# A change to a kernel

A Trainium2 kernel in raw Bass. Each change is traced through the code before it is run; then its result is given, and at the end why.

## The inputs

The reference program's inputs, by name, type and shape:

~~~text
L0_attn_x: float32 [2, 1024, 128]
L0_attn_Wq: float32 [128, 128]
L0_attn_bq: float32 [128]
L0_attn_Wk: float32 [128, 128]
L0_attn_bk: float32 [128]
L0_attn_Wv: float32 [128, 128]
L0_attn_bv: float32 [128]
L0_attn_Wo: float32 [128, 128]
L0_attn_bo: float32 [128]
L0_ffn_Wr: float32 [8, 128]
L0_ffn_br: float32 [8]
L0_ffn_W1: float32 [8, 512, 128]
L0_ffn_b1: float32 [8, 512]
L0_ffn_W2: float32 [8, 128, 512]
L0_ffn_b2: float32 [8, 128]
L1_attn_Wq: float32 [128, 128]
L1_attn_bq: float32 [128]
L1_attn_Wk: float32 [128, 128]
L1_attn_bk: float32 [128]
L1_attn_Wv: float32 [128, 128]
L1_attn_bv: float32 [128]
L1_attn_Wo: float32 [128, 128]
L1_attn_bo: float32 [128]
L1_ffn_Wg: float32 [128, 8]
L1_ffn_W1: float32 [8, 128, 512]
L1_ffn_b1: float32 [8, 512]
L1_ffn_W2: float32 [8, 512, 128]
L1_ffn_b2: float32 [8, 128]
L1_ffn_Ws1: float32 [128, 512]
L1_ffn_bs1: float32 [512]
L1_ffn_Ws2: float32 [512, 128]
L1_ffn_bs2: float32 [128]
~~~

## The kernel

This version passes the check below. Parts that the changes do not touch are left out, as marked.

~~~python
import numpy as np
import concourse.bass as bass
from concourse import mybir
FP32 = mybir.dt.float32
BF16 = mybir.dt.bfloat16
ALU = mybir.AluOpType
ACT = mybir.ActivationFunctionType
AX = mybir.AxisListType
ENG = mybir.EngineType
P = 128
B, S, D = 2, 1024, 128
T = B * S
NT = T // P
TPB = S // P
BANK = 512
NC = T // BANK
# ... lines 17 to 19 left out
H, HD = 16, 8
NEG = 10000.0
EPS = 1e-5
TOPK_EPS = 1e-9
SHARED = 0.1
# ... lines 25 to 30 stand in the diff
FIRST_HEAD = [(12, 0), (8, 4)]
LONG, SHORT = 0, 1
SHORT_REST = [64, 96]
STEPS = 4
NEAR_KEYS = 3 * P - min(SHORT_REST)
# ... lines 36 to 57 left out
def blocks_of(L):
    return (L + 1) * NT + E - 1
def groups_of(L):
    n = blocks_of(L)
    return [range(g, min(g + GROUP, n)) for g in range(0, n, GROUP)]
class Signal:
    def __init__(self, nc, name, step=1):
        self.sem = nc.alloc_semaphore(name)
        self.n = 0
        self.base = 0
        self.step = step
    def by(self, instruction):
        self.n += self.step
        instruction.then_inc(self.sem, self.step)
        return self.n
    def at(self, k):
        return self.base + k * self.step
# ... lines 75 to 95 left out
def build(nc, a, out):
# ... lines 97 to 104 left out
    ident = sb("ident", [P, P])
# ... lines 106 to 147 left out
    before = sb("before", [P, P], BF16)
# ... lines 149 to 160 left out
    routed_x = [nc.dram_tensor(f"routed_x{L}", [blocks_of(L) * P, D], FP32).ap() for L in range(2)]
    routed_y = [nc.dram_tensor(f"routed_y{L}", [blocks_of(L) * P, D], FP32).ap() for L in range(2)]
    rows = sb("rows", [P, 2, GROUP, D])
    rowsT = sb("rowsT", [P, 2, BANK])
    hidden = sb("hidden", [P, 3, FJ, P])
    y_rows = sb("y_rows", [P, 2, GROUP, D])
# ... lines 167 to 206 left out
    banks = [psum[:, n * BANK:(n + 1) * BANK] for n in range(8)]
    pairs = [psum[:, n * BANK:(n + 2) * BANK] for n in (2, 4, 0)]
    turned = psum[:, 6 * BANK:8 * BANK]
    def sig(name):
        return Signal(nc, name)
    def dma(name):
        return Signal(nc, name, 16)
    eps_made, ident_made, const_made, mask_made, zeros_made, counting_made, ones_made, pads_made = map(sig, (
        "eps_made", "ident_made", "const_made", "mask_made", "zeros_made", "counting_made", "ones_made", "pads_made"))
    x_in = [dma(f"x_in{c}") for c in range(NC)]
    ids_in, biases_in, guard_in, shared_in, stored_out = map(dma, ("ids_in", "biases_in", "guard_in", "shared_in", "stored_out"))
    qk_in, v_in, v_biases_in = dma("qk_in"), dma("v_in"), dma("v_biases_in")
    weights_in = [dma(f"weights_in{L}") for L in range(2)]
    experts_in = [dma(f"experts_in{L}") for L in range(2)]
    zeroed = [dma(f"zeroed{L}") for L in range(2)]
    scattered = [dma(f"scattered{L}") for L in range(2)]
    rows_in = [dma(f"rows_in{i}") for i in range(2)]
    y_stored = [dma(f"y_stored{i}") for i in range(2)]
    picked = [dma(f"picked{c}") for c in range(NC)]
    picked_of = [[dma(f"picked_of{c}_{k}") for k in range(2)] for c in range(NC)]
    dve_step, act_step, pool_step = sig("dve_step"), sig("act_step"), sig("pool_step")
    moments, std_made, normed, flipped, xnT_made = map(sig, ("moments", "std_made", "normed", "flipped", "xnT_made"))
    shifted, normed_act = sig("shifted"), sig("normed_act")
    bq0_ready, bq1_ready = sig("bq0_ready"), sig("bq1_ready")
    qk_multiplied, qk_made, v_multiplied, v_added, v_made = map(sig, (
        "qk_multiplied", "qk_made", "v_multiplied", "v_added", "v_made"))
    scored, max_made, exped, probs_flipped, probsT_made, valued, y_made, attn_multiplied, attn_read, attn_made = map(sig, (
        "scored", "max_made", "exped", "probs_flipped", "probsT_made", "valued", "y_made", "attn_multiplied",
# ... lines 235 to 242 stand in the diff
        "squared", "summed", "norms_read", "norms_flipped", "flag_made"))
    tops_made = sig("tops_made")
    v1_multiplied, v1_made, keys_made = sig("v1_multiplied"), sig("v1_made"), sig("keys_made")
    searched, found_read, rows_placed = map(sig, ("searched", "found_read", "rows_placed"))
    shared_up, shared_hidden, shared_down, shared_read = map(sig, ("shared_up", "shared_hidden", "shared_down", "shared_read"))
    s_done, p_made, pv_done, heads_read, merged_made, projected = map(sig, (
        "s_done", "p_made", "pv_done", "heads_read", "merged_made", "projected"))
    every = [tops_made, eps_made, ident_made, const_made, mask_made, zeros_made, counting_made, ones_made, pads_made, ids_in, biases_in,
# ... lines 251 to 257 stand in the diff
             projected]
    every += x_in + [qk_in, v_in, v_biases_in, shifted, normed_act] + weights_in + experts_in + zeroed + scattered + rows_in + y_stored + picked + sum(picked_of, [])
    N_WEIGHTS = [4, 16]
    N_PADS = 1 + 2 * (3 + B)
    def part(c):
        return slice(4 * c, 4 * c + 4)
    def cols(c):
        return slice(c * BANK, (c + 1) * BANK)
    def over_experts(col):
        return col[:, :].unsqueeze(2).to_broadcast([P, NT, E])
    def bias_of(L, i):
# ... lines 269 to 275 stand in the diff
    def projections_general():
        return [("q", c, half) for c in range(NC) for half in range(2)]
    def keys_of_step(A, b, half, j):
        if A.general:
            return kp_general[:, half, j // TPB, j % TPB * P:(j % TPB + 1) * P]
# ... lines 281 to 287 left out
    def in_values(values, parity, lo, hi):
        return values.rearrange("p (r q i) -> p r q i", q=2, i=SLOT)[:, :, parity, lo:hi]
# ... lines 290 to 309 left out
    BEHIND_AT = [{sum(tiles[0:i]): i for i in range(1, TPB) if tiles[i] > 0} for tiles in BEHIND_TILES]
# ... lines 311 to 317 left out
    def pool_scatter(L, parts, pace):
        for k in parts:
            gpsimd.wait_ge(placed.sem, placed.at(L + k + 1))
            for t in range(NT):
                pace(k * NT + t)
                scattered[L].by(gpsimd.indirect_dma_start(
                    out=routed_x[L][:, :], out_offset=bass.IndirectOffsetOnAxis(ap=slots_u[k][:, t:t + 1], axis=0),
                    in_=xn[:, t, :], in_offset=None))
    def pool_gather(L, k, tiles, n0, target, signal, pace):
        for i, t in enumerate(tiles):
# ... lines 328 to 331 left out
    def pool_keys(b):
        gpsimd.wait_ge(weights_in[1].sem, weights_in[1].at(N_WEIGHTS[1]))
# ... lines 334 to 336 left out
    def pool(A):
        eps_made.by(gpsimd.memset(eps[:, :], EPS))
        t = pool_step.by(gpsimd.memset(ident[:, :], 0.0))
        gpsimd.wait_ge(pool_step.sem, t)
        ident_made.by(gpsimd.affine_select(
            out=ident[:, :], in_=ident[:, :], compare_op=ALU.not_equal, fill=1.0, base=0,
# ... lines 343 to 375 left out
        gpsimd.wait_ge(normed.sem, normed.at(NC - 1))
        gpsimd.wait_ge(normed_act.sem, normed_act.at(1))
        gpsimd.wait_ge(zeroed[0].sem, zeroed[0].at(len(groups_of(0))))
        pool_scatter(0, [0], lambda n: pool_after_rows(0, n))
# ... lines 380 to 386 stand in the diff
        gpsimd.wait_ge(zeroed[1].sem, zeroed[1].at(len(groups_of(1))))
        if not A.general:
            pool_keys(0)
            pool_keys(1)
# ... lines 391 to 394 left out
        if A.general:
# ... lines 396 to 398 left out
            for half in range(2):
                for parity in range(2):
                    t = pads_made.by(gpsimd.memset(
                        sums_at[:, half, parity * TPB:(parity + 1) * TPB, :, parity * SLOT + HD], 1.0))
# ... lines 403 to 409 stand in the diff
                            no_pace if A.general else pool_after_step)
        if A.general:
            yield
            for _ in range(2 * B - 1):
                yield
    def sp_weights0():
        ld = weights_in[0]
# ... lines 417 to 420 left out
    def sp_layer1():
        ld = weights_in[1]
# ... lines 423 to 435 left out
        for i, name in enumerate(("bv", "bo")):
# ... lines 437 to 444 left out
        yield from sp_zero(1)
    def sp_experts(L):
        experts_in[L].by(sync.dma_start(w1_all[:, :, :], a[f"L{L}_W1"].rearrange("e d f -> d e f")))
        experts_in[L].by(sync.dma_start(w2_all[:, :, :, :].rearrange("p e j d -> p (e j) d"),
                                        a[f"L{L}_W2"].rearrange("e (j p) d -> p (e j) d", p=P)))
    def sp_zero(L):
        for group in groups_of(L):
            m = len(group)
            zeroed[L].by(sync.dma_start(
                routed_x[L][group[0] * P:(group[0] + m) * P, :].rearrange("(k p) d -> p k d", p=P),
                zeros[:, :].unsqueeze(1).to_broadcast([P, m, D])))
            yield
    def sp_routed(L, beside):
        groups = groups_of(L)
# ... lines 459 to 468 stand in the diff
        for g in range(len(groups)):
            if g + 2 < len(groups):
                load_rows(g + 2)
            for _ in range(3):
                next(beside, None)
            b0, m = groups[g][0], len(groups[g])
            sync.wait_ge(y_read.sem, y_read.at(blocks_before[L] + groups[g][-1] + 1))
            y_stored[g % 2].by(sync.dma_start(
                routed_y[L][b0 * P:(b0 + m) * P, :].rearrange("(k p) d -> p k d", p=P), y_rows[:, g % 2, 0:m, :]))
    def sp(A):
        x_dram = a["L0_attn_x"].rearrange("b (t p) d -> p (b t) d", p=P)
        for c in range(NC):
            x_in[c].by(sync.dma_start(x[:, part(c), :], x_dram[:, part(c), :]))
        ids_in.by(sync.dma_start(ids[:, :, :], a["ids"]))
        sync.wait_ge(zeros_made.sem, zeros_made.at(1))
        for _ in sp_zero(0):
# ... lines 485 to 489 left out
        for _ in later:
# ... lines 491 to 495 left out
        sync.wait_ge(down_done.sem, down_done.at(blocks_of(0)))
# ... lines 497 to 501 left out
        if A.general:
            for _ in range(2 * B + 1):
# ... lines 504 to 506 left out
        if in_parts(A, NC - 1):
            pieces[-1:] = [slice(NT - 4, NT - 2), slice(NT - 2, NT)]
        for n, tiles in enumerate(pieces):
# ... lines 510 to 512 left out
    def keep_busy(n):
        for _ in range(n):
            tensor.transpose(banks[7][:, 0:P], ident[:, :], ident[:, :])
    def pe_flip_xn(c, bank):
        for k in range(4):
            last = tensor.transpose(bank[:, k * P:(k + 1) * P], xn[:, 4 * c + k, :], ident[:, :])
# ... lines 519 to 524 left out
    def pe_counts(L, bank):
        n = E * NT
        flat = chosen[:, :, :].rearrange("p e t -> p (e t)")
        tensor.wait_ge(counting_made.sem, counting_made.at(2))
        tensor.wait_ge(ones_made.sem, ones_made.at(2))
        tensor.wait_ge(centred.sem, centred.at(L + 1))
# ... lines 531 to 555 stand in the diff
            for j in range(FJ):
                last = tensor.matmul(banks[2 + b % 2][:, j * P:(j + 1) * P], w1_block[:, b % 2, j * P:(j + 1) * P],
                                     rowsT[:, g % 2, k * P:(k + 1) * P], start=True, stop=True)
            up_done.by(last)
        def down(b):
            if b >= 4:
                tensor.wait_ge(y_read.sem, y_read.at(b0 + b - 3))
            tensor.wait_ge(hidden_made.sem, hidden_made.at(b0 + b + 1))
            for j in range(FJ):
                last = tensor.matmul(banks[4 + b % 4][:, 0:D], hidden[:, b % 3, j, :],
# ... lines 566 to 581 stand in the diff
            if b == n_blocks - 1:
                yield
            down(b)
    def halves(A, t):
        return [0, GROUP] if t % TPB >= TPB - 2 else [0]
    def halves_before(A, t):
        return sum(len(halves(A, i)) for i in range(t))
    def pe_l0_attention(A, b, beside):
# ... lines 590 to 599 left out
        def flip_probs(t):
# ... lines 601 to 603 left out
            for j in range(A.key_tiles(t - first)):
                if j in halves(A, t)[1:]:
                    probs_flipped.by(last)
                last = tensor.transpose(turned[:, j * P:(j + 1) * P], probs[:, t % 2, j * P:(j + 1) * P], ident[:, :])
            probs_flipped.by(last)
        def value(t):
# ... lines 610 to 612 left out
            for j in range(n):
                if j in halves(A, t):
                    tensor.wait_ge(probsT_made.sem, probsT_made.at(halves_before(A, t) + halves(A, t).index(j) + 1))
# ... lines 616 to 640 left out
    def pe_projections(A, jobs, n0, b):
        sums = [0 if b == 0 else 4]
        def sum_squares(behind):
            while sums[0] < behind:
# ... lines 645 to 647 left out
                if at < 4:
                    c, half = of * CPB + at // 2, at % 2
                    tensor.wait_ge(squared.sem, squared.at(4 * of + at + 1))
                    kind, window = 1 + half, slice(48, 80)
                else:
                    c = of * CPB + 5 - at
                    tensor.wait_ge(proj_read.sem, proj_read.at(8 * of + at + 3))
                    kind, window = 0, slice(32, 64)
                summed.by(tensor.matmul(banks[7][32 * c:32 * c + 32, :], sum_heads[:, kind, window], squares[:, i % N_SQUARES, :],
                                        start=(at == 0 or at == 2), stop=(at >= 4), tile_position=(0, 32 * c)))
        for k, (kind, c, half) in enumerate(jobs):
# ... lines 659 to 667 left out
            else:
                k0, w = piece_of(A, c, 0)
                pe_near(A, bank, c, half, k0, w)
# ... lines 671 to 685 left out
    def pe_near(A, bank, b, half, k0, w):
        if not A.general:
            proj_done.by(tensor.matmul(bank[:, 0:w], wk1[:, half, :], xnT[:, b * S + k0:b * S + k0 + w], start=True, stop=True))
            return
        tensor.matmul(bank[:, 0:w], wk1[:, half, :], xnT[:, b * S + k0:b * S + k0 + w], start=True, stop=False)
        proj_done.by(tensor.matmul(bank[:, 0:w], key_lhs[:, half, :], key_rhs[:, k0:k0 + w], start=False, stop=True))
# ... lines 692 to 709 left out
    def pe_search(A, step, taken):
        kind, at, piece = step
        b = at // TPB
        k = taken[0]
        if kind == "place":
# ... lines 715 to 718 left out
            for half in range(2):
                for m in range(4):
                    last = tensor.transpose(pairs[k % 3][:, half * BANK + m * P:half * BANK + (m + 1) * P],
                                            max_rows[:, m, half, :], ident[:, :])
# ... lines 723 to 729 left out
        for half in range(2):
            keys = keys_searched(A, b, half, piece)
            for r in range(QUADS):
                pair = pairs[(k + r // 2) % 3]
                lo = r % 2 * BANK + half * 2 * P
                rows_ = slice(32 * r, 32 * r + 32)
                last = tensor.matmul(pair[:, lo:lo + 2 * P].rearrange("p (q k) -> p q k", q=2),
# ... lines 737 to 753 left out
        if k == 3:
            shared_down.by(last)
    def search_of_tile(A, n):
        if A.general:
            return []
# ... lines 759 to 765 stand in the diff
            tensor.wait_ge(pads_made.sem, pads_made.at(N_PADS))
            tensor.wait_ge(proj_read.sem, proj_read.at(8 * B))
            tensor.wait_ge(v1_made.sem, v1_made.at(1))
        for n in range(NT):
            pe_shared_up(n)
            if n == 1 and not A.general:
                tensor.wait_ge(norms_read.sem, norms_read.at(1))
                tensor.transpose(banks[7][0:1, 0:P], norms[:, :], ident[:, :])
                tensor.wait_ge(tops_made.sem, tops_made.at(1))
                norms_flipped.by(tensor.matmul(banks[7][0:1, P:P + 1], tops0[:, 0:1], tops0[:, 1:2], start=True, stop=True))
                tensor.wait_ge(v1_made.sem, v1_made.at(B))
            if n == NT - 1:
                pe_shared_down(n - 4)
            for step in search_of_tile(A, n):
                pe_search(A, step, taken)
            if n == 4 and not A.general:
                tensor.wait_ge(flag_made.sem, flag_made.at(1))
                yield
            if 4 <= n < NT - 1:
                pe_shared_down(n - 4)
# ... lines 786 to 792 stand in the diff
        c_first = batches[0] * CPB
        c_last = (batches[-1] + 1) * CPB - 1
        def scores(s, step):
            c, half, j = step
# ... lines 797 to 799 left out
            for r in range(QUADS):
                rows_ = slice(32 * r, 32 * r + 32)
# ... lines 802 to 832 left out
        for s, step in enumerate(steps):
# ... lines 834 to 843 left out
        for _ in range(KEEPING):
            tensor.transpose(banks[4][:, 0:P], ident[:, :], ident[:, :])
# ... lines 846 to 850 left out
    def taken_by_tile(A, n):
        steps = A.search_steps(range(B))
        return sum(2 if step[0] == "tile" else 1 for step in steps[:steps.index(("tile", n, 0)) + 1])
    def search_taken(A, rounds):
        return sum(2 if step[0] == "tile" else 1 for batches in A.rounds()[0:rounds] for step in A.search_steps(batches))
    def pe(A):
# ... lines 857 to 872 left out
        def flip0(c):
            if c == ACT_CHUNK:
                tensor.wait_ge(normed_act.sem, normed_act.at(1))
# ... lines 876 to 880 left out
        tensor.wait_ge(qk_in.sem, qk_in.at(2))
        project_qk0(0)
        flip0(1)
        tensor.wait_ge(v_in.sem, v_in.at(2))
# ... lines 885 to 896 left out
        def free_of_counts():
            tensor.wait_ge(counts_read.sem, counts_read.at(1))
            tensor.wait_ge(v_made.sem, v_made.at(NC))
            tensor.wait_ge(weights_in[0].sem, weights_in[0].at(N_WEIGHTS[0]))
        def free_of_attention():
# ... lines 902 to 911 stand in the diff
        def flips(*chunks):
            for c in chunks:
                tensor.wait_ge(normed.sem, normed.at(NC + c))
                pe_flip_xn(c, banks[(2, 4, 5, 1)[c]])
        pe_l0_attention(A, 1, {})
        tensor.wait_ge(weights_in[1].sem, weights_in[1].at(N_WEIGHTS[1]))
# ... lines 918 to 928 left out
        next(jobs)
        next(jobs)
        pe_logits(0, banks[0])
        next(jobs)
        pe_logits(1, banks[0])
        next(jobs)
        if not A.general:
            next(jobs)
            next(jobs)
        flips(2)
        if not A.general:
            next(jobs)
            next(jobs)
# ... lines 942 to 948 left out
        next(jobs)
        tensor.wait_ge(attn_read.sem, attn_read.at(NT))
        flips(3)
        next(jobs)
        tensor.wait_ge(xnT_made.sem, xnT_made.at(NC + 4))
        pe_logits(3, banks[0])
        for _ in range(2):
            next(jobs)
        pe_counts(1, banks[1])
        for _ in jobs:
# ... lines 959 to 962 left out
        tensor.wait_ge(counts_read.sem, counts_read.at(2))
        def free_of_search():
            if not A.general:
                tensor.wait_ge(found_read.sem, found_read.at(search_taken(A, 1)))
            tensor.wait_ge(shared_read.sem, shared_read.at(NC))
# ... lines 968 to 980 stand in the diff
            return
        end_of_routed()
        yield
        taken = [0]
# ... lines 985 to 1011 left out
    def act_routed(L, func):
        b0 = blocks_before[L]
        scalar.wait_ge(weights_in[L].sem, weights_in[L].at(N_WEIGHTS[L]))
        scalar.wait_ge(named.sem, named.at(L + 1))
        for b in range(blocks_of(L)):
            e = nc.values_load(block_expert[L][0:1, b:b + 1], engines=[ENG.Activation], min_val=0, max_val=E - 1)
            if b >= 3:
                scalar.wait_ge(down_done.sem, down_done.at(b0 + b - 2))
            scalar.wait_ge(up_done.sem, up_done.at(b0 + b + 1))
# ... lines 1021 to 1023 left out
            hidden_made.by(last)
    def act_l0_attention(A, b, beside):
# ... lines 1026 to 1034 left out
        for t in range(first, first + TPB):
# ... lines 1036 to 1039 left out
            for i in range(len(starts) - 1):
                piece = slice(starts[i], starts[i + 1])
# ... lines 1042 to 1051 left out
    def act_tanh0(c):
        scalar.wait_ge(picked[c].sem, picked[c].at(4))
        tanh_made.by(scalar.activation(ffn[:, part(c), :], xn[:, part(c), :], ACT.Tanh, scale=0.5))
    def act_projections(A, jobs, n0, i0):
        i = i0
        for k, (kind, c, half) in enumerate(jobs):
# ... lines 1058 to 1067 left out
            elif kind == "q":
# ... lines 1069 to 1073 left out
                if i >= N_SQUARES:
                    scalar.wait_ge(summed.sem, summed.at(SUMS.index(i - N_SQUARES) + 1))
# ... lines 1076 to 1078 left out
            else:
# ... lines 1080 to 1083 left out
                if i >= N_SQUARES:
                    scalar.wait_ge(summed.sem, summed.at(SUMS.index(i - N_SQUARES) + 1))
# ... lines 1086 to 1088 left out
    def act_keys_general(half, piece, bank):
        part_ = slice(piece * BANK, (piece + 1) * BANK)
# ... lines 1091 to 1101 left out
    def act_heads(A, batches, beside):
        s0 = steps_before(A, batches[0])
        for s in range(sum(len(A.steps(b)) for b in batches)):
# ... lines 1105 to 1113 left out
    def act(A):
# ... lines 1115 to 1117 left out
        for i, name in enumerate(("Wq", "Wk")):
            qk_in.by(scalar.dma_start(wqko0[:, i, :], a[f"L0_attn_{name}"]))
        for i, name in enumerate(("bq", "bk")):
            biases_in.by(scalar.dma_start(bqk0[:, i:i + 1], a[f"L0_attn_{name}"].rearrange("(p o) -> p o", o=1)))
        v_in.by(scalar.dma_start(wvr0[:, 0:D], a["L0_attn_Wv"]))
# ... lines 1123 to 1135 left out
        def normalise0(c):
            scalar.wait_ge(shifted.sem, shifted.at(1))
            for t in range(4 * c, 4 * c + 4):
                last = scalar.activation(xn[:, t, :], x[:, t, :], ACT.Identity, bias=shift[:, t % 4:t % 4 + 1], scale=rstd[:, t:t + 1])
            normed_act.by(last)
        act_root(0, 0)
        v_in.by(scalar.dma_start(wvr0[:, D:D + E], a["L0_router"]))
        v_biases_in.by(scalar.dma_start(bvr0[:, D:D + E], a["L0_ffn_br"].partition_broadcast(P)))
        v_biases_in.by(scalar.dma_start(bvr0[:, 0:D], a["L0_attn_bv"].partition_broadcast(P)))
# ... lines 1145 to 1172 left out
        scalar.wait_ge(weights_in[1].sem, weights_in[1].at(N_WEIGHTS[1]))
# ... lines 1174 to 1179 left out
        for _ in range(3):
            next(jobs)
        act_root(NC + 2, 2)
        next(jobs)
        act_tanh0(3)
        if not A.general:
            next(jobs)
            next(jobs)
        copies(2)
        for _ in jobs:
# ... lines 1190 to 1195 left out
        next(jobs)
        copies(3)
        for _ in jobs:
# ... lines 1199 to 1209 left out
        def exp_logits():
            scalar.wait_ge(centred.sem, centred.at(3))
            exped_logits.by(scalar.activation(logits[:, :, :], logits[:, :, :], ACT.Exp))
            exped_logits.by(scalar.activation(top2[:, :], top2[:, :], ACT.Exp))
# ... lines 1214 to 1244 left out
        last = dve_step.by(vector.reciprocal(rstd[:, part(c)], std[:, part(c)]))
# ... lines 1246 to 1250 left out
        last = dve_step.by(vector.tensor_reduce(top[:, :], values[:, :, :], AX.X, ALU.max))
        yield
        vector.wait_ge(dve_step.sem, last)
        last = dve_step.by(vector.tensor_tensor(work[:, :, :], values[:, :, :], over_experts(top), ALU.is_equal))
        vector.wait_ge(dve_step.sem, last)
        last = dve_step.by(vector.tensor_tensor(
            work[:, :, :], work[:, :, :], first_rank[:, :].unsqueeze(1).to_broadcast([P, NT, E]), ALU.mult))
        vector.wait_ge(dve_step.sem, last)
        yield
        last = dve_step.by(vector.tensor_reduce(top_rank[:, :], work[:, :, :], AX.X, ALU.max))
        vector.wait_ge(dve_step.sem, last)
        last = dve_step.by(vector.tensor_tensor(onehot[:, :, :], work[:, :, :], over_experts(top_rank), ALU.is_equal))
        vector.wait_ge(dve_step.sem, last)
    def dve_dispatch(L, bank):
        n_blocks = blocks_of(L)
        as_et = [hot[k][:, :, :].rearrange("p t e -> p e t") for k in range(L + 1)]
        if L == 0:
            vector.wait_ge(ids_in.sem, ids_in.at(1))
            centred.by(vector.tensor_copy(chosen[:, :, :], as_et[0]))
        else:
            centred.by(vector.tensor_tensor(chosen[:, :, :], as_et[0], as_et[1], ALU.add))
# ... lines 1272 to 1275 left out
        vector.wait_ge(counted.sem, counted.at(L + 1))
        last = dve_step.by(vector.tensor_tensor_scan(
            upto[:, :, :].rearrange("p e t -> p (e t)"), ones_f[:, :], in_tile, 0.0, ALU.mult, ALU.add))
        vector.wait_ge(dve_step.sem, last)
        vector.tensor_copy(cum[:, 1:E + 1], upto[:, :, NT - 1])
        last = counts_read.by(vector.tensor_tensor(
            place[:, :, :], bank[:, 0:n].rearrange("p (e t) -> p e t", t=NT), upto[:, :, :], ALU.add))
        yield
        vector.wait_ge(counts_read.sem, last)
        last = dve_step.by(vector.tensor_tensor(count[:, 1:E + 1], cum[:, 1:E + 1], cum[:, 0:E], ALU.subtract))
        vector.wait_ge(dve_step.sem, last)
        last = dve_step.by(vector.tensor_tensor(
            over[:, :, :], count[:, 1:E + 1].unsqueeze(2).to_broadcast([P, E, NT]),
            ids[:, 1, 0:NT].unsqueeze(1).to_broadcast([P, E, NT]), ALU.is_gt))
        yield
        vector.wait_ge(dve_step.sem, last)
        last = dve_step.by(vector.tensor_reduce(n_blk[:, 1:E + 1], over[:, :, :], AX.X, ALU.add))
        vector.wait_ge(dve_step.sem, last)
        last = dve_step.by(vector.tensor_tensor_scan(end[:, 1:E + 1], ones_f[:, 0:E], n_blk[:, 1:E + 1], 0.0, ALU.mult, ALU.add))
        vector.wait_ge(dve_step.sem, last)
        last = dve_step.by(vector.scalar_tensor_tensor(out=base[:, 0:E], in0=end[:, 0:E], scalar=float(P), in1=cum[:, 0:E],
                                                       op0=ALU.mult, op1=ALU.subtract))
        yield
        vector.wait_ge(dve_step.sem, last)
        last = dve_step.by(vector.tensor_tensor(
            place[:, :, :], place[:, :, :], base[:, 0:E].unsqueeze(2).to_broadcast([P, E, NT]), ALU.add))
        for k, o in enumerate(as_et):
# ... lines 1303 to 1306 left out
            with nc.allow_low_precision(reason="whole numbers of one row each"):
                last = placed.by(vector.tensor_reduce(slots_u[k][:, :], product[:, :, :].rearrange("p e t -> p t e"), AX.X, ALU.add))
            vector.wait_ge(placed.sem, last)
            last = dve_step.n
        yield
        last = dve_step.by(vector.tensor_tensor(
            past[:, 0:n_blocks, :], end[0:1, 1:E + 1].unsqueeze(1).to_broadcast([1, n_blocks, E]),
            ids[0:1, 0, 0:n_blocks].unsqueeze(2).to_broadcast([1, n_blocks, E]), ALU.is_le))
        vector.wait_ge(dve_step.sem, last)
        last = dve_step.by(vector.tensor_reduce(block_f[:, 0:n_blocks], past[:, 0:n_blocks, :], AX.X, ALU.add))
        vector.wait_ge(dve_step.sem, last)
        named.by(vector.tensor_scalar(block_expert[L][:, 0:n_blocks], block_f[:, 0:n_blocks], float(E - 1), None, ALU.min))
    def dve_route_top_one():
# ... lines 1320 to 1323 left out
        yield from dve_one_hot(v_logits[:, :, D:D + E], hot[0], top1)
        yield from dve_dispatch(0, banks[1])
    def dve_route_top_two():
# ... lines 1327 to 1330 left out
        yield from dve_one_hot(logits, hot[0], top1)
        last = dve_step.by(vector.scalar_tensor_tensor(out=rest[:, :, :], in0=hot[0][:, :, :], scalar=-3.0e38,
                                                       in1=logits[:, :, :], op0=ALU.mult, op1=ALU.add))
        vector.wait_ge(dve_step.sem, last)
        yield from dve_one_hot(rest, hot[1], top2)
        yield from dve_dispatch(1, banks[1])
        yield
        vector.tensor_tensor(logits[:, :, :], logits[:, :, :], over_experts(top1), ALU.subtract)
        centred.by(vector.tensor_tensor(top2[:, :], top2[:, :], top1[:, :], ALU.subtract))
    def dve_weights():
        vector.wait_ge(exped_logits.sem, exped_logits.at(2))
        last = dve_step.by(vector.tensor_reduce(top1[:, :], logits[:, :, :], AX.X, ALU.add))
        vector.wait_ge(dve_step.sem, last)
        last = dve_step.by(vector.scalar_tensor_tensor(out=top_rank[:, :], in0=top1[:, :], scalar=TOPK_EPS, in1=top2[:, :],
                                                       op0=ALU.mult, op1=ALU.add))
        vector.wait_ge(dve_step.sem, last)
        last = dve_step.by(vector.tensor_scalar(top_rank[:, :], top_rank[:, :], 1.0, None, ALU.add))
        vector.wait_ge(dve_step.sem, last)
        last = dve_step.by(vector.reciprocal(weight1[:, :], top_rank[:, :]))
        vector.wait_ge(dve_step.sem, last)
        last = dve_step.by(vector.tensor_tensor(weight2[:, :], top2[:, :], weight1[:, :], ALU.mult))
        vector.wait_ge(dve_step.sem, last)
    def dve_tops(n):
        if n < 2 * NC:
            i, c = divmod(n, NC)
            dve_step.by(vector.tensor_reduce(tops_of[:, i, c:c + 1], (qT, kT)[i][:, cols(c)], AX.X, ALU.max))
            return
        vector.wait_ge(dve_step.sem, dve_step.n)
# ... lines 1359 to 1372 stand in the diff
                vector.wait_ge(up_done.sem, up_done.at(b0 + b - 1))
            w1_made.by(vector.tensor_copy(
                w1_block[:, b % 2, :], w1_all[:, bass.ds(value[b], 1), :].rearrange("p o f -> p (o f)")))
        vector.wait_ge(experts_in[L].sem, experts_in[L].at(2))
        if L == 1:
            vector.wait_ge(shared_in.sem, shared_in.at(3))
        vector.wait_ge(named.sem, named.at(L + 1))
# ... lines 1380 to 1395 stand in the diff
                b2_rows[L][:, bass.ds(value[b], 1), :].rearrange("p o d -> p (o d)"), ALU.add))
            if b in beside:
                beside[b]()
    def dve_gate0(c):
        vector.wait_ge(attn_made.sem, attn_made.at(4 * c + 4))
        vector.wait_ge(tanh_made.sem, tanh_made.at(c + 1))
        last = dve_step.by(vector.scalar_tensor_tensor(
            out=ffn[:, part(c), :], in0=ffn[:, part(c), :], scalar=1.0, in1=xn[:, part(c), :], op0=ALU.add, op1=ALU.mult))
        vector.wait_ge(dve_step.sem, last)
        last = dve_step.by(vector.scalar_tensor_tensor(
            out=ffn[:, part(c), :], in0=ffn[:, part(c), :], scalar=0.5, in1=attn[:, part(c), :], op0=ALU.mult, op1=ALU.mult))
# ... lines 1407 to 1411 left out
        last = dve_step.by(vector.tensor_scalar(picked1[:, part(c), :], picked1[:, part(c), :], 0.5, 0.5, ALU.mult, ALU.add))
        vector.wait_ge(dve_step.sem, last)
        last = dve_step.by(vector.tensor_tensor(picked1[:, part(c), :], picked1[:, part(c), :], ffn[:, part(c), :], ALU.mult))
        vector.wait_ge(dve_step.sem, last)
        last = dve_step.by(vector.tensor_tensor(ffn[:, part(c), :], picked1[:, part(c), :], bias_of(1, 1), ALU.mult))
        vector.wait_ge(dve_step.sem, last)
        last = gated.by(vector.tensor_tensor(x[:, part(c), :], x[:, part(c), :], ffn[:, part(c), :], ALU.add))
        vector.wait_ge(gated.sem, last)
    def dve_l0_attention(A, b, beside, ahead_of_last=None):
        first = b * TPB
        def scale(t):
            i = t - first
            w = A.key_tiles(i) * P
            pair = pairs[t % 2]
            vector.wait_ge(scored.sem, scored.at(t + 1))
            if (i + 1) * P < w:
                vector.tensor_scalar(pair[:, (i + 1) * P:w], pair[:, (i + 1) * P:w], -NEG, None, ALU.add)
            last = dve_step.by(vector.tensor_tensor(pair[:, i * P:(i + 1) * P], pair[:, i * P:(i + 1) * P], mask[:, :], ALU.add))
            vector.wait_ge(dve_step.sem, last)
            max_made.by(vector.tensor_reduce(neg_max[:, t:t + 1], pair[:, 0:w], AX.X, ALU.max, negate=True))
        def output(t):
            vector.wait_ge(exped.sem, exped.at(t + 1))
            last = dve_step.by(vector.reciprocal(inv_sum[:, t:t + 1], row_sum[:, t:t + 1]))
            vector.wait_ge(attn_multiplied.sem, attn_multiplied.at(t + 1))
            vector.wait_ge(dve_step.sem, last)
            last = attn_read.by(vector.scalar_tensor_tensor(
                out=attn[:, t, :], in0=banks[1][:, 0:D], scalar=inv_sum[:, t:t + 1], in1=bvo[:, 0, 1, :],
                op0=ALU.mult, op1=ALU.add))
            vector.wait_ge(attn_read.sem, last)
            attn_made.by(vector.tensor_relu(attn[:, t, :], attn[:, t, :]))
        scale(first)
        scale(first + 1)
        for t in range(first, first + TPB):
            if t + 2 < first + TPB:
                scale(t + 2)
            for step in beside.get(t - first, ()):
                step()
            if t > first:
                output(t - 1)
        if ahead_of_last:
            ahead_of_last()
        output(first + TPB - 1)
    def dve_put_values(values, bank, parity, half, psum_at, rows_=slice(0, P)):
# ... lines 1455 to 1458 left out
    def dve_values_near(A, b):
        vector.wait_ge(v1_multiplied.sem, v1_multiplied.at(b + 1))
        for half in range(2):
# ... lines 1462 to 1464 left out
            dve_put_values(values[0], NEAR_VALUES[b], SHORT, half, 2 * D + QUADS * HD * half, slice(0, m))
            dve_put_values(values[0], NEAR_VALUES[b], LONG, half, 2 * D + QUADS * HD * half, slice(m, P))
# ... lines 1467 to 1479 left out
        kind, at, piece = step
# ... lines 1481 to 1509 left out
    def search_count(A, k):
        n = 0
        for i, step in enumerate(step for batches in A.rounds() for step in A.search_steps(batches)):
# ... lines 1513 to 1517 left out
        last = dve_step.by(vector.tensor_reduce(
            norm_row[:, :, :, :], banks[7][0:1, 0:P].rearrange("o (b c w h) -> o w b h c", w=2, b=B, c=CPB), AX.X, ALU.max))
        vector.wait_ge(dve_step.sem, last)
        last = dve_step.by(vector.tensor_tensor(norm_row[:, 0, :, :], norm_row[:, 0, :, :], norm_row[:, 1, :, :], ALU.mult))
        vector.wait_ge(dve_step.sem, last)
        last = dve_step.by(vector.tensor_tensor(
            norm_row[:, 0, :, :], norm_row[:, 0, :, :], limits[:, :].unsqueeze(1).to_broadcast([1, B, H]), ALU.subtract))
        vector.wait_ge(dve_step.sem, last)
        last = dve_step.by(vector.tensor_reduce(
            worst[:, :], norm_row[:, 0, :, :].rearrange("o b h -> o (b h)"), AX.X, ALU.max))
        vector.wait_ge(dve_step.sem, last)
        last = dve_step.by(vector.scalar_tensor_tensor(
            out=worst[:, :], in0=banks[7][0:1, P:P + 1], scalar=SCORE_LIMIT, in1=worst[:, :], op0=ALU.subtract, op1=ALU.max))
        vector.wait_ge(dve_step.sem, last)
        flag_made.by(vector.tensor_scalar(flag[:, :], worst[:, :], 0.0, None, ALU.is_lt))
    def dve_combine(c):
        last = dve_step.by(vector.tensor_tensor(
            ffn[:, part(c), :], ffn[:, part(c), :], shared_b2[:, :].unsqueeze(1).to_broadcast([P, 4, D]), ALU.add))
        for k, (source, weight) in enumerate(((picked1, weight1), (xn, weight2))):
            vector.wait_ge(picked_of[c][k].sem, picked_of[c][k].at(4))
# ... lines 1538 to 1543 left out
    def dve_heads(A, batches, beside):
        c_first = batches[0] * CPB
        c_last = (batches[-1] + 1) * CPB - 1
        def project(c):
            vector.wait_ge(projected.sem, projected.at(c + 1))
            if in_parts(A, c):
                dve_finish(slice(4 * c, 4 * c + 2), in_rows(LAST_OUT[0])[:, 0:2, :], dve_step)
                vector.wait_ge(projected.sem, projected.at(c + 2))
                dve_finish(slice(4 * c + 2, 4 * c + 4), in_rows(LAST_OUT[1])[:, 2:4, :], heads_read)
            else:
                dve_output(A, c, SUM_BANK if c < c_last else LAST_OUT[0])
        def merge(u, q, all_read):
            c, half = divmod(u, 2)
            k = slice(q.start // 32, q.stop // 32)
# ... lines 1558 to 1572 left out
        for u in range(2 * c_first, 2 * (c_first + CPB * len(batches))):
# ... lines 1574 to 1576 left out
            for i in range(parts):
                merge(u, slice(i * BANK // parts, (i + 1) * BANK // parts), i == parts - 1)
# ... lines 1579 to 1589 left out
        last = signal.by(vector.tensor_tensor(picked1[:, tiles, :], heads, picked1[:, tiles, :], ALU.mult))
# ... lines 1591 to 1595 left out
    def dve(A):
# ... lines 1597 to 1601 left out
        def moments0(c):
            vector.wait_ge(x_in[c].sem, x_in[c].at(1))
# ... lines 1604 to 1612 left out
        last = dve_step.by(vector.reciprocal(rstd[:, part(ACT_CHUNK)], std[:, part(ACT_CHUNK)]))
        vector.wait_ge(dve_step.sem, last)
        shifted.by(vector.scalar_tensor_tensor(out=shift[:, :], in0=mv[:, part(ACT_CHUNK), 0], scalar=-1.0,
# ... lines 1616 to 1618 left out
        vector.wait_ge(v_biases_in.sem, v_biases_in.at(2))
        for c in range(NC):
            values0(c)
        routing = dve_route_top_one()
        for _ in range(ROUTED_AHEAD0):
            next(routing)
# ... lines 1625 to 1631 stand in the diff
        bq1_ready.by(vector.scalar_tensor_tensor(out=bq1_made[:, :], in0=bq1[:, :], scalar=HD ** -0.5,
                                                 in1=slot_cols[:, 2:4], op0=ALU.mult, op1=ALU.add))
        last = dve_step.by(vector.tensor_scalar(shared_b2[:, :], shared_b2[:, :], SHARED, None, ALU.mult))
        vector.wait_ge(dve_step.sem, last)
        dve_l0_attention(A, 1, {
# ... lines 1637 to 1644 left out
        routing = dve_route_top_two()
        for _ in range(ROUTED_AHEAD + 1):
            next(routing)
        if not A.general:
            dve_values_near(A, 0)
        for _ in range(PLACED_AT - ROUTED_AHEAD - 1):
            next(routing)
# ... lines 1652 to 1659 left out
        for _ in routing:
# ... lines 1661 to 1665 left out
        routed1 = dve_routed(1, {})
        for n in range(NT):
# ... lines 1668 to 1670 left out
            if n == NT - 3:
                next(routed1)
        next(routed1)
        if not A.general:
            dve_search(A, A.search_steps(range(B))[-1], taken)
        for _ in routed1:
# ... lines 1677 to 1705 left out
    for program in quick:
        next(program)
    held = nc.values_load(flag[0:1, 0:1], min_val=0, max_val=1)
    for program in quick:
        for _ in program:
            pass
    for s in every:
        s.base = s.n
    with nc.If(held < 1):
        nc.all_engine_barrier()
        meeting = [engine_program(Arm(True)) for engine_program in (pool, sp, pe, act, dve)]
        while meeting:
            ended = [next(program, "end") for program in meeting]
# ... lines 1719 to 1731 left out
def kernel(**inputs):
    import concourse.bacc as bacc
    from concourse.bass_utils import run_bass_kernel_spmd
# ... lines 1735 to 1744 left out
    for L in range(2):
# ... lines 1746 to 1771 left out
    for half in range(2):
        m = SHORT_REST[half]
        pieces = [(SHORT, 0, m, S - P - m), (LONG, m, 3 * P, S - 3 * P + m), (SHORT, 3 * P, 4 * P, S - P)]
        for parity, lo, hi, k0 in pieces:
            for quad in range(QUADS):
                at, h = 32 * quad + SLOT * parity, head_at(half, quad, parity)
                key_adds[at:at + HD, half, lo:hi] = g["L1_attn_bk"][h * HD:(h + 1) * HD, None]
                key_adds[at + MAX_AT, half, lo:hi] = 1.0
                key_adds[at + BIAS_AT, half, lo:hi] = np.float32(slope(h)) * position[k0:k0 + hi - lo]
# ... lines 1781 to 1801 left out
~~~

## The check

Each version is built for the chip and then run in the instruction-level simulator with its race detector on. The run must end, and the outputs must be finite and agree with the reference within bounds. A version can fail by a data race, a semaphore race, a deadlock, NaN or inf, wrong values, a read of memory that it has not written, or a refusal by the build. The simulator fills memory that was never written with NaN and refuses most reads of bytes that still belong to an earlier tile.

## Change 1, to the kernel above

~~~diff
--- before.py
+++ after.py
@@ -25,6 +25,8 @@
 UNDERFLOW = 105.0
 MAX_BLOCKS = 48
 GROUP = BANK // P
+SQUARE = 32
+SQUARES_ACROSS = P // SQUARE
 SLOT = 16
 QUADS = 4
 MAX_AT, BIAS_AT = HD, HD + 1
@@ -235,8 +237,8 @@
         "attn_read", "attn_made"))
     routed, logits_made, centred, exped_logits, counted, counts_read, placed, named = map(sig, (
         "routed", "logits_made", "centred", "exped_logits", "counted", "counts_read", "placed", "named"))
-    rows_flipped, rowsT_made, w1_made, up_done, hidden_made, down_done, y_read = map(sig, (
-        "rows_flipped", "rowsT_made", "w1_made", "up_done", "hidden_made", "down_done", "y_read"))
+    rowsT_made, w1_made, up_done, hidden_made, down_done, y_read = map(sig, (
+        "rowsT_made", "w1_made", "up_done", "hidden_made", "down_done", "y_read"))
     tanh_made, combined, gated, x_made = map(sig, ("tanh_made", "combined", "gated", "x_made"))
     proj_done, proj_read = sig("proj_done"), sig("proj_read")
     squared, summed, norms_read, norms_flipped, flag_made = map(sig, (
@@ -251,7 +253,7 @@
              guard_in, shared_in, stored_out, dve_step, act_step, pool_step, moments, std_made, normed, flipped,
              xnT_made, bq0_ready, bq1_ready, qk_multiplied, qk_made, v_multiplied, v_added, v_made, scored, max_made, exped,
              probs_flipped, probsT_made, valued, y_made, attn_multiplied, attn_read, attn_made, routed, logits_made,
-             centred, exped_logits, counted, counts_read, placed, named, rows_flipped, rowsT_made, w1_made, up_done,
+             centred, exped_logits, counted, counts_read, placed, named, rowsT_made, w1_made, up_done,
              hidden_made, down_done, y_read, tanh_made, gated, x_made, proj_done, proj_read, squared, summed,
              norms_read, norms_flipped, flag_made, v1_multiplied, v1_made, keys_made, searched, found_read, rows_placed, combined,
              shared_up, shared_hidden, shared_down, shared_read, s_done, p_made, pv_done, heads_read, merged_made,
@@ -269,7 +271,13 @@
         return bvo[:, L, i, :].unsqueeze(1).to_broadcast([P, 4, D])
     blocks_before = [0, blocks_of(0)]
     groups_before = [0, len(groups_of(0))]
-    loads_before = [[0, 0], [len(groups_of(0)[i::2]) for i in range(2)]]
+    stores_before = [[0, 0], [len(groups_of(0)[i::2]) for i in range(2)]]
+    def pieces_of(L, g):
+        m = len(groups_of(L)[g])
+        return [(0, 1), (1, m)] if g == 0 else [(0, m)]
+    def pieces_before(L, g, step=1):
+        ahead = [(l, i) for l in range(L + 1) for i in range(len(groups_of(l))) if l < L or i < g]
+        return sum(len(pieces_of(l, i)) for l, i in ahead if (i - g) % step == 0)
     def projections(b):
         c0, c1 = b * CPB, b * CPB + 1
         return [("q", c0, 0), ("q", c0, 1), ("q", c1, 0), ("q", c1, 1), ("near", b, 0), ("near", b, 1), ("all", c1, 0), ("all", c0, 0)]
@@ -380,7 +388,7 @@
         gpsimd.wait_ge(xnT_made.sem, xnT_made.at(NC))
         gpsimd.wait_ge(scattered[0].sem, scattered[0].at(NT))
         for i in range(2):
-            gpsimd.wait_ge(y_stored[i].sem, y_stored[i].at(loads_before[1][i]))
+            gpsimd.wait_ge(y_stored[i].sem, y_stored[i].at(stores_before[1][i]))
         for c in range(NC):
             pool_gather(0, 0, range(4 * c, 4 * c + 4), 4 * c, xn, picked[c], lambda n: pool_after_rows(1, n))
         gpsimd.wait_ge(normed.sem, normed.at(2 * NC - 1))
@@ -403,7 +411,7 @@
             gpsimd.wait_ge(pads_made.sem, t)
         gpsimd.wait_ge(scattered[1].sem, scattered[1].at(2 * NT))
         for i in range(2):
-            gpsimd.wait_ge(y_stored[i].sem, y_stored[i].at(loads_before[1][i] + len(groups_of(1)[i::2])))
+            gpsimd.wait_ge(y_stored[i].sem, y_stored[i].at(stores_before[1][i] + len(groups_of(1)[i::2])))
         for c in range(NC):
             for k in range(2):
                 pool_gather(1, k, range(4 * c, 4 * c + 4), 8 * c + 4 * k, (picked1, xn)[k], picked_of[c][k],
@@ -459,10 +467,14 @@
         g0 = groups_before[L]
         def load_rows(g):
             if g0 + g >= 2:
-                sync.wait_ge(rows_flipped.sem, rows_flipped.at(g0 + g - 1 if g >= 2 else g0))
-            b0, m = groups[g][0], len(groups[g])
-            rows_in[g % 2].by(sync.dma_start(
-                rows[:, g % 2, 0:m, :], routed_x[L][b0 * P:(b0 + m) * P, :].rearrange("(k p) d -> p k d", p=P)))
+                sync.wait_ge(rowsT_made.sem, rowsT_made.at(pieces_before(L, max(g - 1, 0))))
+            for lo, hi in pieces_of(L, g):
+                k0 = groups[g][0] + lo
+                from_rows = routed_x[L][k0 * P:(k0 + hi - lo) * P, :].rearrange("(k r) d -> r k d", r=SQUARE)
+                for j in range(SQUARES_ACROSS):
+                    dims = slice(j * SQUARE, (j + 1) * SQUARE)
+                    rows_in[g % 2].by(sync.dma_start(
+                        rows[dims, g % 2, lo:hi, :].rearrange("r k (i c) -> r (k i) c", c=SQUARE), from_rows[:, :, dims]))
         sync.wait_ge(scattered[L].sem, scattered[L].at(NT * (L + 1)))
         load_rows(0)
         load_rows(1)
@@ -531,25 +543,15 @@
         tensor.matmul(bank[:, 0:n], before[:, :], flat, start=True, stop=True)
         counted.by(tensor.matmul(bank[:, n:2 * n], ones_b[:, :], flat, start=True, stop=True))
     NEAR_VALUES = [banks[6], banks[0]]
-    FIRST_ROWS = [banks[2], banks[6]]
-    def bank_of_rows(L, g):
-        return FIRST_ROWS[L] if g == 0 else banks[g % 2]
     def pe_routed(L, free):
-        n_blocks, groups = blocks_of(L), groups_of(L)
-        g0, b0 = groups_before[L], blocks_before[L]
+        n_blocks, b0 = blocks_of(L), blocks_before[L]
         value = {}
-        def flip_rows(g):
-            tensor.wait_ge(rows_in[g % 2].sem, rows_in[g % 2].at(loads_before[L][g % 2] + g // 2 + 1))
-            if g >= 2:
-                tensor.wait_ge(rowsT_made.sem, rowsT_made.at(g0 + g - 1))
-            for k in range(len(groups[g])):
-                last = tensor.transpose(bank_of_rows(L, g)[:, k * P:(k + 1) * P], rows[:, g % 2, k, :], ident[:, :])
-            rows_flipped.by(last)
         def up(b):
             g, k = divmod(b, GROUP)
             value[b] = nc.values_load(block_expert[L][0:1, b:b + 1], engines=[ENG.PE], min_val=0, max_val=E - 1)
-            if k == 0:
-                tensor.wait_ge(rowsT_made.sem, rowsT_made.at(g0 + g + 1))
+            starts = [lo for lo, hi in pieces_of(L, g)]
+            if k in starts:
+                tensor.wait_ge(rowsT_made.sem, rowsT_made.at(pieces_before(L, g) + starts.index(k) + 1))
             if b >= 2:
                 tensor.wait_ge(hidden_made.sem, hidden_made.at(b0 + b - 1))
             tensor.wait_ge(w1_made.sem, w1_made.at(b0 + b + 1))
@@ -566,16 +568,11 @@
                                      w2_all[:, bass.ds(value[b], 1), j, :].rearrange("p o d -> p (o d)"),
                                      start=(j == 0), stop=(j == FJ - 1))
             down_done.by(last)
-        flip_rows(0)
-        yield
         tensor.wait_ge(named.sem, named.at(L + 1))
         tensor.wait_ge(experts_in[L].sem, experts_in[L].at(2))
         up(0)
         for b in range(n_blocks):
-            g = b // GROUP
             if b + 1 < n_blocks:
-                if (b + 1) % GROUP == GROUP // 2 and g + 1 < len(groups):
-                    flip_rows(g + 1)
                 up(b + 1)
             if b == 0:
                 free()
@@ -759,7 +756,7 @@
         steps = A.search_steps(range(B))
         starts = [i for i, step in enumerate(steps) if step[0] == "tile"] + [len(steps) - 1]
         return steps[starts[n]:starts[n + 1]]
-    def pe_search_and_shared(A, routed1):
+    def pe_search_and_shared(A):
         taken = [0]
         tensor.wait_ge(shared_in.sem, shared_in.at(3))
         if not A.general:
@@ -786,7 +783,6 @@
         for n in range(NT - 4, NT):
             pe_shared_down(n)
         tensor.wait_ge(shared_hidden.sem, shared_hidden.at(4 * FJ))
-        next(routed1)
         if not A.general:
             pe_search(A, A.search_steps(range(B))[-1], taken)
     def pe_heads(A, batches, ahead_of_second):
@@ -902,10 +898,8 @@
             tensor.wait_ge(attn_read.sem, attn_read.at(TPB))
             tensor.wait_ge(probsT_made.sem, probsT_made.at(halves_before(A, TPB)))
         pe_l0_attention(A, 0, {0: [free_of_counts]})
-        routed0 = pe_routed(0, free_of_attention)
-        next(routed0)
         pe_l0_last(0)
-        for _ in routed0:
+        for _ in pe_routed(0, free_of_attention):
             pass
         tensor.wait_ge(hidden_made.sem, hidden_made.at(blocks_of(0)))
         tensor.wait_ge(y_read.sem, y_read.at(blocks_of(0)))
@@ -968,13 +962,12 @@
         if A.general:
             tensor.wait_ge(proj_read.sem, proj_read.at(2 * NC))
         routed1 = pe_routed(1, free_of_search)
-        yield from pe_search_and_shared(A, routed1)
+        yield from pe_search_and_shared(A)
         next(routed1)
         def end_of_routed():
             for _ in routed1:
                 pass
             tensor.wait_ge(y_read.sem, y_read.at(blocks_of(0) + blocks_of(1)))
-        tensor.wait_ge(rowsT_made.sem, rowsT_made.at(groups_before[1] + len(groups_of(1))))
         tensor.wait_ge(hidden_made.sem, hidden_made.at(blocks_of(0) + blocks_of(1)))
         if not A.general:
             pe_heads(A, range(B), end_of_routed)
@@ -1359,14 +1352,15 @@
         tops_made.by(vector.tensor_reduce(tops0[:, :], tops_of[:, :, :], AX.X, ALU.max))
     def dve_routed(L, beside):
         n_blocks, groups = blocks_of(L), groups_of(L)
-        g0, b0 = groups_before[L], blocks_before[L]
+        b0 = blocks_before[L]
         value = {}
-        def copy_rowsT(g):
-            m = len(groups[g]) * P
+        def turn_rows(g):
             if g >= 2:
                 vector.wait_ge(up_done.sem, up_done.at(b0 + groups[g - 2][-1] + 1))
-            vector.wait_ge(rows_flipped.sem, rows_flipped.at(g0 + g + 1))
-            rowsT_made.by(vector.tensor_copy(rowsT[:, g % 2, 0:m], bank_of_rows(L, g)[:, 0:m]))
+            for i, (lo, hi) in enumerate(pieces_of(L, g)):
+                vector.wait_ge(rows_in[g % 2].sem, rows_in[g % 2].at(SQUARES_ACROSS * (pieces_before(L, g, 2) + i + 1)))
+                rowsT_made.by(vector.transpose(rowsT[:, g % 2, lo * P:hi * P],
+                                               rows[:, g % 2, lo:hi, :].rearrange("p k d -> p (k d)")))
         def fetch_w1(b):
             value[b] = nc.values_load(block_expert[L][0:1, b:b + 1], engines=[ENG.DVE], min_val=0, max_val=E - 1)
             if b >= 2:
@@ -1380,16 +1374,16 @@
         fetch_w1(0)
         fetch_w1(1)
         yield
-        copy_rowsT(0)
+        turn_rows(0)
         yield
         for b in range(n_blocks):
             g, k = divmod(b, GROUP)
             if b + 1 < n_blocks and (b + 1) % GROUP == GROUP // 2 and g + 1 < len(groups):
-                copy_rowsT(g + 1)
+                turn_rows(g + 1)
             if b + 2 < n_blocks:
                 fetch_w1(b + 2)
             if k == 0 and g >= 2:
-                vector.wait_ge(y_stored[g % 2].sem, y_stored[g % 2].at(loads_before[L][g % 2] + g // 2))
+                vector.wait_ge(y_stored[g % 2].sem, y_stored[g % 2].at(stores_before[L][g % 2] + g // 2))
             vector.wait_ge(down_done.sem, down_done.at(b0 + b + 1))
             y_read.by(vector.tensor_tensor(
                 y_rows[:, g % 2, k, :], banks[4 + b % 4][:, 0:D],
@@ -1625,7 +1619,8 @@
         vector.wait_ge(mask_made.sem, mask_made.at(1))
         vector.wait_ge(weights_in[0].sem, weights_in[0].at(N_WEIGHTS[0]))
         routed0 = dve_routed(0, {} if A.general else {4 + n: lambda n=n: dve_tops(n) for n in range(2 * NC + 1)})
-        dve_l0_attention(A, 0, {0: [lambda: next(routing, None)], 4: [lambda: next(routed0)]}, lambda: next(routed0))
+        dve_l0_attention(A, 0, {0: [lambda: next(routing, None)], 4: [lambda: next(routed0)]})
+        next(routed0)
         for _ in routed0:
             pass
         vector.wait_ge(weights_in[1].sem, weights_in[1].at(N_WEIGHTS[1]))
~~~

### Trace

1. The diff, hunk by hunk.
- Constants SQUARE=32, SQUARES_ACROSS=4.
- `rows_flipped` leaves the declarations and `every`.
- `loads_before` becomes `stores_before`; `pieces_of` and `pieces_before` are new.
- Pool: two `y_stored` waits use the new name.
- SP `load_rows`: waits on `rowsT_made`; four DMAs per piece into `rows`, counted on `rows_in[g % 2]`.
- PE: `flip_rows`, `FIRST_ROWS` and the first yield go; `up` waits per piece.
- PE callers: one `next` fewer in each layer, and the final `rowsT_made` wait is gone.
- DVE: `copy_rowsT` becomes `turn_rows`, a `vector.transpose` from `rows` to `rowsT`.
- DVE layer 0: the second `next(routed0)` moves after the attention.

2. Does the data land in the right layout? The source view `"(k r) d -> r k d"` with r=32 takes 4m squares of 32 rows, sliced to 32 columns j. The destination `rows[dims, slot, lo:hi, :]` viewed as `"r k (i c) -> r (k i) c"` is [32, 4m, 32]. Both shapes are [32, 4m, 32]. Thus rows[32j+r, k, 32i+c] = x[128k+32i+r, 32j+c]. The Trainium skill's VectorE page says the DVE transpose works on independent 32x32 blocks, so rowsT[32j+c, 128k+32i+r] receives that element. That is feature by token, as `up` expects. The destination's partition stays in dim 0. The layout question closes. Both operands are SBUF FP32; the skill does not state a dtype limit for this transpose.

3. Do the counts agree? `pieces_of(L, 0)` = [(0,1),(1,4)], others one piece. `pieces_before(0,0)`=0, (0,1)=2, (0,2)=3. `up(0)` waits `rowsT_made` 1, `up(1)` waits 2, `up(4)` waits 3, `up(8)` waits 4. DVE increments once per piece in that order. With the parity filter, group 0 waits for 4 and 8 DMAs on `rows_in[0]`; group 2 has `pieces_before(0,2,2)`=2 and waits for 12; group 1 waits for 4 on `rows_in[1]`. For L=1, g=0 the sum covers all even groups of layer 0, and for g=1 all odd ones. Totals match the issued DMAs, so no count is unreachable.

4. Can a slot be overwritten before it is turned? `load_rows(2)` waits for `pieces_before(0,1)`=2, so both pieces of group 0 are turned. `load_rows(3)` waits for 3, group 1 turned. A middle trip, g=4, waits for `pieces_before(0,3)`=4, group 2 turned. In layer 1, g=0 and g=1 both wait for every piece of layer 0. The last groups follow the same form. Closed by `sync.wait_ge(rowsT_made.sem, ...)`.

5. Is `rowsT` overwritten while PE reads it? For g>=2 `turn_rows` waits `up_done` through the last block of g-2. In layer 1 the first turns follow DVE's layer 0 waits on every `down_done`, which follow every `up` on PE. Closed.

6. Is there a cycle? SP loads g+2 once group g is turned, then waits `y_read` of group g. DVE turns g+1 half-way through group g, and its data was issued one SP round earlier. PE's `up(4)` needs the turn of group 1, which DVE makes at b=1, before it waits `down_done` 2. PE has one yield left: in layer 0 the for loop absorbs it, and in layer 1 `next(routed1)` reaches it at the last block. DVE's yields still number two before the blocks. No cycle is visible.

7. Do removed waits expose a PSUM bank? `up(0)` and `up(1)` write banks 2 and 3 before `free()`. In layer 0 they need `rowsT_made`, now incremented after `output(first + TPB - 1)`, whose `exped` wait covers the reads of the score pairs. The dropped final wait guarded banks 0, 1 and the first-row banks against DVE copies, which no longer exist. Later users of the down banks still have `y_read` and `free`. Closed on the printed lines.

8. Does one piece's wait identify that piece's DMAs? SP runs `for lo, hi in pieces_of(L, g)` and `for j in range(SQUARES_ACROSS)` with no wait between. For group 0 of layer 0 eight DMAs go out back to back: four for block 0, four for blocks 1 to 3, all `rows_in[g % 2].by(...)`, each adding 16. The final value is 128. DVE first waits `rows_in[0].at(4 * (0 + 0 + 1))` = 64 and then transposes `rows[:, 0, 0:1, :]`.

9. Could the issue order close that? The Trainium skill's DMA page states that completion is not FIFO per issuing engine, that each DMA's 16 arrives as separate increments from engines that finish independently, and that two DMAs in flight sharing a semaphore let the lower wait pass before the earlier one has landed. Value 64 can be reached, for example, with three DMAs of piece 0 complete and the other 16 increments coming partly from its fourth DMA and partly from piece 1. A square j of block 0 may then still be in flight while DVE reads its partitions. No other wait of DVE separates the pieces, and `load_rows(1)` counts on `rows_in[1]`.

10. Is the other wait sound? The second piece waits 128, the whole total outstanding on that semaphore, so it is good. Later groups, one piece of four DMAs, wait for totals too, since the next load to the slot follows the turn. Layer 1's group 0 repeats the fault: its base is settled, then eight DMAs are issued and the wait asks for base plus 64. Do the printed DMA waits elsewhere ask for partial totals? `qk_in.at(2)`, `scattered[0].at(NT)`, `zeroed[0].at(len(groups_of(0)))`, `experts_in[L].at(2)` are full counts, and `x_in`, `picked` are split by chunk. The new wait differs from all of these.

11. Weighing. Layout, totals, slot reuse and bank use close. The wait at 64 of 128 on `rows_in[0]` can be met by either piece's increments, on the ordinary path in layer 0. The same place is a possible read of unlanded rows, but its root is the ambiguous wait, which a race detector is expected to name first as a semaphore race. The remaining chance of a pass lies in the simulator treating DMAs of one queue as ordered.

Verdict before the run: it fails with a semaphore race (chance of passing: 14 in 100).

### Result

The version failed with a semaphore race.

~~~text
SemaphoreRace: DVE (I-3560) waits for semaphore $128 rows_in0 >= 64, which can be met by SP (I-355) (incremented it to 16), SP (I-356) (incremented it to 32), SP (I-357) (incremented it to 48), SP (I-358) (incremented it to 64) and also by SP (I-359) (incremented it to 80), SP (I-360) (incremented it to 96), SP (I-361) (incremented it to 112), SP (I-362) (incremented it to 128): on hardware the wait may pass after either.
~~~

## Trying a fix

Steps 8 to 10 found this fault. DVE (I-3560) waits for rows_in0 >= 64, while SP (I-355) to (I-358), block 0, and SP (I-359) to (I-362), blocks 1 to 3, raise one semaphore to 128. Piece 0 needs its own semaphore, in both layers.

~~~diff
--- before.py
+++ after.py
@@ -223,5 +223,5 @@
     zeroed = [dma(f"zeroed{L}") for L in range(2)]
     scattered = [dma(f"scattered{L}") for L in range(2)]
-    rows_in = [dma(f"rows_in{i}") for i in range(2)]
+    rows_in = [dma(f"rows_in{i}") for i in range(3)]
     y_stored = [dma(f"y_stored{i}") for i in range(2)]
     picked = [dma(f"picked{c}") for c in range(NC)]
@@ -276,7 +276,11 @@
         m = len(groups_of(L)[g])
         return [(0, 1), (1, m)] if g == 0 else [(0, m)]
-    def pieces_before(L, g, step=1):
+    def pieces_before(L, g):
         ahead = [(l, i) for l in range(L + 1) for i in range(len(groups_of(l))) if l < L or i < g]
-        return sum(len(pieces_of(l, i)) for l, i in ahead if (i - g) % step == 0)
+        return sum(len(pieces_of(l, i)) for l, i in ahead)
+    def arrival(L, g, lo):
+        if g == 0 and lo == 0:
+            return rows_in[2], L + 1
+        return rows_in[g % 2], stores_before[L][g % 2] + g // 2 + 1
     def projections(b):
         c0, c1 = b * CPB, b * CPB + 1
@@ -474,5 +478,5 @@
                 for j in range(SQUARES_ACROSS):
                     dims = slice(j * SQUARE, (j + 1) * SQUARE)
-                    rows_in[g % 2].by(sync.dma_start(
+                    arrival(L, g, lo)[0].by(sync.dma_start(
                         rows[dims, g % 2, lo:hi, :].rearrange("r k (i c) -> r (k i) c", c=SQUARE), from_rows[:, :, dims]))
         sync.wait_ge(scattered[L].sem, scattered[L].at(NT * (L + 1)))
@@ -1358,6 +1362,7 @@
             if g >= 2:
                 vector.wait_ge(up_done.sem, up_done.at(b0 + groups[g - 2][-1] + 1))
-            for i, (lo, hi) in enumerate(pieces_of(L, g)):
-                vector.wait_ge(rows_in[g % 2].sem, rows_in[g % 2].at(SQUARES_ACROSS * (pieces_before(L, g, 2) + i + 1)))
+            for lo, hi in pieces_of(L, g):
+                landed, loads = arrival(L, g, lo)
+                vector.wait_ge(landed.sem, landed.at(SQUARES_ACROSS * loads))
                 rowsT_made.by(vector.transpose(rowsT[:, g % 2, lo * P:hi * P],
                                                rows[:, g % 2, lo:hi, :].rearrange("p k d -> p (k d)")))
~~~

Block 0 of each layer now counts four DMAs on rows_in[2]; every group's other piece counts four on its parity semaphore. Each wait asks for everything issued there so far, and the next loads follow rowsT_made, hence the wait. The added semaphore takes the place of rows_flipped, and every already includes the whole list. A use of rows_in in an unprinted line, or a second fault hidden by the first, remains the risk. Chance of passing: 86 in 100.

The patched version passed the check.

The pass confirms the cause and the patch in the simulator; the patched version was not run on a chip. The patch cures the fault: in both layers block 0 and the rest of group 0 are counted apart. It adds no wait and gives up no part of the change, since block 0 can still be turned before blocks 1 to 3 land. The printed lines show no other place to mend.

## Why change 1 failed

The rule that decides the case is that, for a wait on DMAs in flight, an increment which the wait did not count is safe only if it is ordered after the wait or after the increments that were counted. Those of the second piece are ordered after neither: the Trainium skill's DMA page says that completion is not FIFO per issuing engine.

Before the change each group was one DMA, and `flip_rows` waited for everything outstanding on its semaphore.

A chip would be harmed too: `vector.transpose` could read squares of block 0 that have not landed (not run).

The trace in hindsight. The forecast was right. Steps 8 and 9 decided it, and step 10's contrast, that the second piece waits for the whole 128, also holds. The result settles step 11's doubt: the race detector does not take the completions of these DMAs, all issued from SP, as ordered. The pass of the patched version supports steps 2 and 4 to 7, on layout, slot reuse, the absence of a cycle and bank use, in the simulator only. Step 7 rested partly on left-out lines of the attention code.

To carry over. When a load that one semaphore counts is split so that a consumer can start on its first part, check that every increment a wait does not count is ordered after that wait or after the increments it counts; otherwise wait for the whole total or give each part its own semaphore. A partial count over DMAs in flight together does not name which of them landed.
